# A change to a kernel

A Trainium2 kernel in Tile for eight cores. Each change is traced through the code before it is run; then its result is given, and at the end why.

## The inputs

From the reference program:

~~~python
kernel_name = 'mk_macaron_d1_jaxref_r8_4f45bb'
~~~

The reference program's inputs, by name, type and shape, before any split over the cores:

~~~text
L0_attn_x: bfloat16 [8, 1024, 128]
L0_attn_time_decay: bfloat16 [128]
L0_attn_time_first: bfloat16 [128]
L0_attn_time_mix_k: bfloat16 [1, 1, 128]
L0_attn_time_mix_v: bfloat16 [1, 1, 128]
L0_attn_time_mix_r: bfloat16 [1, 1, 128]
L0_attn_Wk: bfloat16 [128, 128]
L0_attn_Wv: bfloat16 [128, 128]
L0_attn_Wr: bfloat16 [128, 128]
L0_attn_Wo: bfloat16 [128, 128]
L0_ffn_Wq: bfloat16 [128, 512]
L0_ffn_Wkv: bfloat16 [128, 1024]
L0_ffn_Ws: bfloat16 [128, 8]
L0_ffn_Wo: bfloat16 [8, 64, 128]
L0_ffn_bo: bfloat16 [8, 128]
~~~

## The kernel

This version passes the check below.

~~~python
from concourse import bass, mybir
F32 = mybir.dt.float32
BF = mybir.dt.bfloat16
ACT = mybir.ActivationFunctionType
ALU = mybir.AluOpType
LN_S = 5.545177444479562
def input_shard_spec():
    return {"L0_attn_x": (("core_a", "core_b", "hbm"), None, None)}
class Eng:
    def __init__(self, k, key, eng):
        self.k, self.key, self.eng = k, key, eng
    def __getattr__(self, op):
        f = getattr(self.eng, op)
        def call(*a, **kw):
            self.k.clock(self.key, op, a, kw)
            return f(*a, **kw)
        return call
class K:
    def __init__(self, tc, ins, outs, pools):
        self.tc, self.nc, self.ins, self.outs = tc, tc.nc, ins, outs
        self.const, self.work, self.big, self.psS, self.psA, self.psO = pools
        self.uid = 0
        nc = self.nc
        self.V, self.A, self.L, self.T = (Eng(self, k, e) for k, e in (("V", nc.vector), ("A", nc.scalar), ("L", nc.gpsimd), ("T", nc.tensor)))
        self.free = dict.fromkeys("VALT", 0.0)
        self.ready, self.last, self.owner = {}, {}, {}
        self.rings = {}
        self.gens = []
        self.done = set()
    def cost(self, key, op, out, reads):
        n = 1
        for d in out.shape[1:]:
            n *= d
        psum = any(x.space != out.space or "PS" in str(x.space) for x in reads + [out])
        wide = max(mybir.dt.size(x.dtype) if hasattr(mybir.dt, "size") else (2 if x.dtype == BF else 4) for x in reads + [out])
        ptr = sum(1 for x in reads if len(x.shape) == 2 and x.shape[1] == 1)
        if key == "T":
            return max(n / 2.0, 32)
        if key == "A":
            return (51 if psum else 93) + n / 1.2 + 93 * ptr
        if key == "L":
            return 100 + 2.3 * n if op == "tensor_tensor" else 190 + 0.83 * n + 40 * ptr
        if "scan" in op:
            c = 2
        elif op == "reciprocal":
            c = 8
        elif psum:
            c = 1
        elif op == "tensor_scalar" or op == "tensor_copy":
            c = 0.25 if wide == 2 else 0.5
        else:
            c = 0.5 if wide == 2 and op == "tensor_tensor" else 1
        return 68 + n * c / 0.96 + 55 * ptr
    @staticmethod
    def key_of(x):
        return x.tensor.name
    def operands(self, a, kw):
        aps = [x for x in list(a) + list(kw.values()) if hasattr(x, "tensor")]
        out = kw.get("out", a[0] if a and hasattr(a[0], "tensor") else None)
        if out is None:
            out = aps[0]
        return out, [x for x in aps if x is not out]
    def start_time(self, key, out, reads):
        t = self.free[key]
        for x in reads:
            e = self.owner.get(x.tensor.name)
            t = max(t, self.ready.get(x.tensor.name, 0.0) + (60 if e == key else 220))
        return max(t, self.slot_time.get(out.tensor.name, 0.0))
    slot_time = {}
    def clock(self, key, op, a, kw):
        out, reads = self.operands(a, kw)
        t = self.start_time(key, out, reads) + self.cost(key, op, out, reads)
        self.free[key] = t
        for x in reads + [out]:
            n = x.tensor.name
            self.last[n] = max(self.last.get(n, 0.0), t)
        n = out.tensor.name
        self.ready[n] = t
        self.owner[n] = key
    def pick(self, engines, op, out, reads):
        best = min(engines, key=lambda e: self.start_time(e, out, reads) + self.cost(e, op, out, reads))
        return getattr(self, best)
    def copy(self, out, in_):
        e = self.pick("AV", "tensor_copy", out, [in_])
        (e.copy if e is self.A else e.tensor_copy)(out, in_)
    def ring_time(self, tag, bufs, ahead=0):
        r = self.rings.setdefault(tag, [])
        k = len(r) + ahead - bufs
        return self.last.get(r[k], 0.0) + 200 if 0 <= k < len(r) else 0.0
    def enter(self, tag, bufs, t):
        self.slot_time = dict(self.slot_time)
        self.slot_time[t.tensor.name] = self.ring_time(tag, bufs)
        self.rings[tag].append(t.tensor.name)
        return t
    def aux(self, shape, dtype=F32):
        self.uid += 1
        return self.enter("aux", 3, self.psA.tile(list(shape), dtype, name="aux%d" % self.uid, tag="aux"))
    def tmp(self, shape, dtype, tag, bufs=2):
        self.uid += 1
        return self.enter(tag, bufs, self.work.tile(list(shape), dtype, name="%s_%d" % (tag, self.uid), tag=tag, bufs=bufs))
    def mm(self, out, **kw):
        n = 1
        for d in kw["rhs"].shape[1:]:
            n *= d
        o = kw["rhs"]
        t = self.start_time("T", out, [kw["lhsT"], o]) + max(n / 2.0, 32)
        self.free["T"] = t
        for x in (out, kw["lhsT"], o):
            self.last[x.tensor.name] = max(self.last.get(x.tensor.name, 0.0), t)
        self.ready[out.tensor.name] = t
        self.owner[out.tensor.name] = "T"
        self.nc.tensor.matmul(out, **kw)
    def tp(self, out, in_, ident):
        self.clock("T", "transpose", (out, in_), {})
        self.nc.tensor.transpose(out, in_, ident)
    def setup(self):
        nc, ins, const = self.nc, self.ins, self.const
        P, G = "L0_attn_", "L0_ffn_"
        x0 = const.tile([128, 4, 2, 128], BF, name="x0")
        self.x0 = [x0[:, w] for w in range(4)]
        xv = ins[P + "x"][0].rearrange("(w p b) c -> p w b c", w=4, b=2)
        nc.sync.dma_start(out=x0[:, 0:1], in_=xv[:, 0:1])
        nc.sync.dma_start(out=x0[:, 1:4], in_=xv[:, 1:4])
        self.wkv = const.tile([128, 1024], BF, name="wkv")
        nc.sync.dma_start(out=self.wkv[:, 512:1024], in_=ins[G + "Wkv"][:, 512:1024])
        self.wq = const.tile([128, 512], BF, name="wq")
        self.ws = const.tile([128, 8], BF, name="ws")
        nc.scalar.dma_start(out=self.ws[:], in_=ins[G + "Ws"][:, :])
        nc.scalar.dma_start(out=self.wq[:], in_=ins[G + "Wq"][:, :])
        nc.scalar.dma_start(out=self.wkv[:, 0:512], in_=ins[G + "Wkv"][:, 0:512])
        nc.scalar.preload_act_table_set("natural_log_exp_and_others")
        self.ident = const.tile([128, 128], BF, name="ident")
        nc.gpsimd.memset(self.ident[:], 0.0)
        nc.gpsimd.affine_select(
            out=self.ident[:], in_=self.ident[:], compare_op=ALU.not_equal, fill=1.0, base=0,
            pattern=[[-1, 128]], channel_multiplier=1)
        self.epsb = const.tile([128, 1], F32, name="epsb")
        nc.gpsimd.memset(self.epsb[:], 1e-5)
        self.tie = const.tile([128, 8, 2], F32, name="tie")
        nc.gpsimd.iota(self.tie[:], pattern=[[-1, 8], [0, 2]], base=0, channel_multiplier=0,
                       allow_small_or_imprecise_dtypes=True)
        nc.gpsimd.tensor_scalar(out=self.tie[:], in0=self.tie[:], scalar1=2.0 ** -21, scalar2=0.0, op0=ALU.mult, op1=ALU.add)
        self.ltri = const.tile([128, 128], BF, name="ltri")
        nc.gpsimd.memset(self.ltri[:], 0.0)
        nc.gpsimd.affine_select(
            out=self.ltri[:], in_=self.ltri[:], compare_op=ALU.is_ge, fill=1.0, base=0,
            pattern=[[-1, 128]], channel_multiplier=1)
        self.ones = const.tile([128, 128], BF, name="ones")
        nc.gpsimd.memset(self.ones[:], 1.0)
        self.iota2 = const.tile([128, 128, 2], BF, name="iota2")
        nc.gpsimd.iota(self.iota2[:], pattern=[[1, 128], [0, 2]], base=0, channel_multiplier=0,
                       allow_small_or_imprecise_dtypes=True)
        self.iotap = const.tile([128, 1], F32, name="iotap")
        nc.gpsimd.iota(self.iotap[:], pattern=[[0, 1]], base=0, channel_multiplier=1,
                       allow_small_or_imprecise_dtypes=True)
        self.vaug = [[self.big.tile([128, 8, 65], BF, name="vaug%d_%d" % (f, j)) for j in range(8)] for f in range(2)]
        for v in self.vaug[0] + self.vaug[1]:
            nc.gpsimd.memset(v[:, :, 64:65], 1.0)
        self.lnsb = const.tile([128, 1], F32, name="lnsb")
        nc.gpsimd.memset(self.lnsb[:], -LN_S)
        self.xnt2 = self.big.tile([128, 1025], BF, name="xnt2")
        nc.gpsimd.memset(self.xnt2[:, 0:1], 0.0)
        self.aa = self.big.tile([128, 1025], F32, name="aa")
        self.bb = self.big.tile([128, 1025], F32, name="bb")
        nc.gpsimd.memset(self.aa[:, 0:1], 0.0)
        nc.gpsimd.memset(self.bb[:, 0:1], 0.0)
    def setup_m(self):
        const = self.const
        wT = [const.tile([128, 4, 128], BF, name="wT%d" % a) for a in range(2)]
        for a, w in enumerate((self.wq, self.wkv)):
            yield (w,)
            pt = self.aux((128, 4, 128), BF)
            for hp in range(4):
                self.tp(pt[:, hp, :], w[:, hp * 128:hp * 128 + 128], self.ident[:])
            self.copy(wT[a][:], pt[:])
        self.M = [const.tile([128, 4, 128], BF, name="M%d" % hb) for hb in range(2)]
        yield (wT[1],)
        for hb in range(2):
            pm = self.psS.tile([128, 512], F32, name="pm%d" % hb, tag="S")
            s = slice(64 * hb, 64 * hb + 64)
            for hp in range(4):
                self.mm(pm[:, 128 * hp:128 * hp + 128], lhsT=wT[0][s, hp, :], rhs=wT[1][s, hp, :], start=True, stop=True)
            self.copy(self.M[hb][:].rearrange("p a b -> p (a b)"), pm[:])
    def setup_late(self):
        nc, ins, const = self.nc, self.ins, self.const
        V, A, L = self.V, self.A, self.L
        P, G = "L0_attn_", "L0_ffn_"
        self.wof = const.tile([128, 4, 128], BF, name="wof")
        nc.sync.dma_start(out=self.wof[:], in_=ins[G + "Wo"].rearrange("(a b) d e -> (b d) a e", b=2))
        boB = const.tile([16, 128], BF, name="boB")
        nc.sync.dma_start(out=boB[:], in_=ins[G + "bo"][:, :].unsqueeze(1).to_broadcast([8, 2, 128]))
        self.boblk = const.tile([16, 2, 128], BF, name="boblk")
        m2 = const.tile([16, 8, 2], F32, name="m2")
        nc.gpsimd.memset(m2[:], 0.0)
        nc.gpsimd.affine_select(
            out=m2[:], in_=m2[:], compare_op=ALU.not_equal, fill=1.0, base=0,
            pattern=[[-2, 8], [-1, 2]], channel_multiplier=1)
        sel2 = const.tile([16, 2], F32, name="sel2")
        V.tensor_reduce(out=sel2[:], in_=m2[:].rearrange("p h i -> p i h"), axis=mybir.AxisListType.X, op=ALU.add)
        for i in range(2):
            L.tensor_scalar(out=self.boblk[:, i, :], in0=boB[:], scalar1=sel2[:, i:i + 1], scalar2=0.0,
                                    op0=ALU.mult, op1=ALU.add)
        def col(name, ap):
            raw = const.tile([128, 1], BF, name=name + "_b")
            nc.sync.dma_start(out=raw[:], in_=ap)
            t = const.tile([128, 1], F32, name=name)
            L.tensor_copy(t[:], raw[:])
            return t
        td = col("td", ins[P + "time_decay"].rearrange("(p o) -> p o", o=1))
        self.u = col("tf", ins[P + "time_first"].rearrange("(p o) -> p o", o=1))
        mix = {n: col("mix" + n, ins[P + "time_mix_" + n].rearrange("a b (p o) -> p (a b o)", o=1)) for n in "kvr"}
        self.ew = const.tile([128, 1], F32, name="ew")
        A.activation(self.ew[:], td[:], ACT.Exp)
        A.activation(self.ew[:], self.ew[:], ACT.Exp, scale=-1.0)
        self.eu = const.tile([128, 1], F32, name="eu")
        A.activation(self.eu[:], self.u[:], ACT.Exp)
        yield ()
        self.A_, self.B_ = {}, {}
        pt = self.aux((128, 4, 128), BF)
        for k, (n, nm) in enumerate((("k", "Wk"), ("v", "Wv"), ("r", "Wr"), ("o", "Wo"))):
            raw = const.tile([128, 128], BF, name="raw" + n)
            nc.sync.dma_start(out=raw[:], in_=ins[P + nm][:, :])
            self.tp(pt[:, k, :], raw[:], self.ident[:])
        yield ()
        wt = const.tile([128, 4, 128], BF, name="wt")
        V.tensor_copy(wt[:], pt[:])
        self.wot = wt[:, 3, :]
        for k, n in enumerate("kvr"):
            om = const.tile([128, 1], F32, name="om" + n)
            L.tensor_scalar(out=om[:], in0=mix[n][:], scalar1=-1.0, scalar2=1.0, op0=ALU.mult, op1=ALU.add)
            for d, s in ((self.A_, mix[n]), (self.B_, om)):
                d[n] = const.tile([128, 128], BF, name="AB%s%d" % (n, d is self.A_))
                L.tensor_scalar(out=d[n][:], in0=wt[:, k, :], scalar1=s[:], scalar2=0.0, op0=ALU.mult, op1=ALU.add)
            yield ()
    def layernorm(self, X, xn, engines="VAL"):
        V, A = self.V, self.A
        n = 2 * len(X)
        yield tuple(X)
        st = self.tmp([128, n, 6], F32, "st%d" % n)
        for k in range(n):
            V.bn_stats(st[:, k, :], X[k // 2][:, k % 2, :])
        sm, df, qq, rs, nb = (self.tmp([128, n], F32, t + str(n)) for t in ("sm", "df", "qq", "rs", "nb"))
        V.tensor_tensor(out=df[:], in0=st[:, :, 1], in1=st[:, :, 4], op=ALU.subtract)
        V.tensor_tensor(out=qq[:], in0=st[:, :, 2], in1=st[:, :, 5], op=ALU.add)
        V.tensor_tensor(out=sm[:], in0=st[:, :, 1], in1=st[:, :, 4], op=ALU.add)
        V.tensor_tensor(out=df[:], in0=df[:], in1=df[:], op=ALU.mult)
        V.scalar_tensor_tensor(out=qq[:], in0=df[:], scalar=32.0, in1=qq[:], op0=ALU.mult, op1=ALU.add)
        yield (qq,)
        A.activation(rs[:], qq[:], ACT.Ln, bias=self.epsb[:], scale=1.0 / 128)
        A.activation(rs[:], rs[:], ACT.Exp, scale=-0.5)
        yield (rs,)
        V.scalar_tensor_tensor(out=nb[:], in0=sm[:], scalar=-0.5, in1=rs[:], op0=ALU.mult, op1=ALU.mult)
        for k in range(n):
            o, i = xn[k // 2][:, k % 2, :], X[k // 2][:, k % 2, :]
            e = self.pick(engines, "tensor_scalar", o, [i, rs[:, k:k + 1], nb[:, k:k + 1]])
            if e is A:
                A.activation(o, i, ACT.Identity, bias=nb[:, k:k + 1], scale=rs[:, k:k + 1])
            else:
                e.tensor_scalar(out=o, in0=i, scalar1=rs[:, k:k + 1], scalar2=nb[:, k:k + 1], op0=ALU.mult, op1=ALU.add)
    def transposed(self, xn):
        pt = self.aux((128, 2, 128), BF)
        for b in range(2):
            self.tp(pt[:, b, :], xn[:, b, :], self.ident[:])
        return pt
    def ffn_alloc(self, f):
        big = self.big
        s = type("F", (), {})()
        s.f = f
        s.xn = [big.tile([128, 2, 128], BF, name="xn%d_%d" % (f, w)) for w in range(4)]
        s.xnT = [big.tile([128, 2, 128], BF, name="xnT%d_%d" % (f, w)) for w in range(4)]
        s.v = self.vaug[f]
        s.scr = [self.nc.dram_tensor("scr%d_%d" % (f, w), [32, 128], BF) for w in range(4)]
        s.wpt, s.posB, s.wB, s.sel, s.G, s.selT, s.O, s.P = {}, {}, {}, {}, {}, {}, {}, {}
        return s
    def ffn_keys(self, s, w):
        yield (s.xn[w],)
        pt = self.transposed(s.xn[w])
        self.copy(s.xnT[w][:], pt[:])
    def ffn_v(self, s, w):
        for b in range(2):
            yield (s.xnT[w],)
            pv = self.aux((128, 8, 64))
            self.mm(pv[:].rearrange("p h d -> p (h d)"), lhsT=s.xnT[w][:, b, :], rhs=self.wkv[:, 512:1024], start=True, stop=True)
            self.copy(s.v[2 * w + b][:, :, 0:64], pv[:])
    def ffn_gate(self, s, w):
        nc, V, A = self.nc, self.V, self.A
        yield (s.xnT[w],)
        pl = self.aux((128, 2, 8))
        for b in range(2):
            self.mm(pl[:, b, :], lhsT=s.xnT[w][:, b, :], rhs=self.ws[:], start=True, stop=True)
        l = self.tmp([128, 8, 2], F32, "l")
        V.tensor_tensor(out=l[:], in0=pl[:].rearrange("p i h -> p h i"), in1=self.tie[:], op=ALU.add)
        top = self.tmp([128, 2, 8], F32, "top")
        for b in range(2):
            V.max(top[:, b, :], l[:, :, b])
        mask = self.tmp([128, 8, 2], BF, "mask")
        V.tensor_tensor(out=mask[:], in0=l[:], in1=top[:, :, 2].unsqueeze(1).to_broadcast([128, 8, 2]), op=ALU.is_ge)
        off = self.tmp([128, 8, 2], F32, "off")
        V.tensor_scalar(out=off[:], in0=mask[:], scalar1=-256.0, scalar2=256.0, op0=ALU.mult, op1=ALU.add)
        sg = self.tmp([128, 8, 2], F32, "sg")
        A.activation(sg[:], l[:], ACT.Exp, scale=-1.0)
        yield (mask,)
        pp = self.aux((128, 8, 2))
        self.mm(pp[:], lhsT=self.ltri[:], rhs=mask[:].rearrange("p h i -> p (h i)"), start=True, stop=False)
        self.mm(pp[:, :, 1], lhsT=self.ones[:], rhs=mask[:, :, 0], start=False, stop=True)
        wp = self.tmp([128, 2, 8, 2], BF, "wp")
        V.tensor_tensor(out=wp[:, 1], in0=pp[:], in1=off[:], op=ALU.add)
        s.sel[w] = []
        for a in range(2):
            sel = self.tmp([128, 4, 128, 2], BF, "sel%d" % a, 4)
            s.sel[w].append(sel)
            V.tensor_tensor(
                out=sel[:], in0=self.iota2[:].unsqueeze(1).to_broadcast([128, 4, 128, 2]),
                in1=wp[:, 1, 4 * a:4 * a + 4].unsqueeze(2).to_broadcast([128, 4, 128, 2]), op=ALU.is_equal)
        self.done.add(("g", s.f, w))
        yield (sel,)
        V.tensor_scalar(out=sg[:], in0=sg[:], scalar1=1.0, scalar2=None, op0=ALU.add)
        V.reciprocal(sg[:], sg[:])
        V.scalar_tensor_tensor(out=wp[:, 0], in0=sg[:], scalar=0.5, in1=mask[:], op0=ALU.mult, op1=ALU.mult)
        yield (wp,)
        pwt = self.aux((32, 128), BF)
        self.tp(pwt[:], wp[:].rearrange("p a h b -> p (a h b)"), self.ident[:])
        wpt = s.wpt[w] = self.tmp([32, 128], BF, "wpt", 5)
        V.tensor_copy(wpt[:], pwt[:])
        scr = s.scr[w]
        nc.sync.dma_start(out=scr[:, :], in_=wpt[:])
        s.posB[w] = self.tmp([128, 8, 256], BF, "posB", 4)
        nc.sync.dma_start(
            out=s.posB[w][:], in_=scr[16:32, :].rearrange("(o h b) t -> o h (b t)", o=1, h=8).to_broadcast([128, 8, 256]))
        s.wB[w] = self.tmp([128, 4, 256], BF, "wB", 4)
        for hb in range(2):
            nc.sync.dma_start(
                out=s.wB[w][64 * hb:64 * hb + 64],
                in_=scr[0:16, :].rearrange("(o a c b) t -> o c a (b t)", o=1, c=2, b=2)[:, hb].to_broadcast([64, 4, 256]))
        self.ready[s.posB[w].tensor.name] = self.ready[wpt.tensor.name] + 6000
        yield (s.posB[w],)
        s.selT[w] = self.tmp([128, 8, 256], BF, "selT", 4)
        V.tensor_scalar(out=s.selT[w][:], in0=s.posB[w][:], scalar1=self.iotap[:], scalar2=None, op0=ALU.is_equal)
    def ffn_query(self, s, w):
        while ("g", s.f, w) not in self.done:
            yield None
        xns = []
        for a in range(2):
            yield (s.sel[w][a],)
            x = self.tmp([128, 4, 128], BF, "xns%d" % a, 2)
            xns.append(x)
            px = self.aux((128, 4, 128))
            for b in range(2):
                self.mm(px[:], lhsT=s.xn[w][:, b, :], rhs=s.sel[w][a][:, :, :, b], start=(b == 0), stop=(b == 1))
            self.copy(x[:], px[:])
        G = []
        for a in range(2):
            yield (xns[a],) + tuple(self.M)
            Gs = self.tmp([128, 4, 128], BF, "G%d" % a, 4)
            pg = self.aux((128, 4, 128))
            for k in range(4):
                h = 4 * a + k
                self.mm(pg[:, k, :], lhsT=self.M[h % 2][:, h // 2, :], rhs=xns[a][:, k, :], start=True, stop=True)
            self.copy(Gs[:], pg[:])
            G.append(Gs)
        s.G[w] = G
    def ffn_scores(self, s, w, j):
        Pm = []
        for a in range(2):
            S = self.enter("S", 3, self.psS.tile([128, 512], F32, name="S%d_%d_%d_%d" % (s.f, w, j, a), tag="S"))
            self.mm(S[:], lhsT=s.xnT[j // 2][:, j % 2, :], rhs=s.G[w][a][:].rearrange("p h t -> p (h t)"), start=True, stop=True)
            P = self.tmp([128, 4, 128], BF, "Pm%d" % a, 16)
            self.A.activation(P[:].rearrange("p h t -> p (h t)"), S[:], ACT.Exp, scale=0.125)
            Pm.append(P)
        s.P[w, j] = Pm
    def ffn_values(self, s, w, j, k):
        Pm = s.P.pop((w, j))
        if k == 0:
            s.O[w] = self.enter("O", 1, self.psO.tile([128, 2, 512], F32, name="O%d_%d" % (s.f, w), tag="O"))
        for h in range(8):
            self.mm(s.O[w][:, h // 4, 65 * (h % 4):65 * (h % 4) + 65], lhsT=Pm[h // 4][:, h % 4, :], rhs=s.v[j][:, h, :],
                    start=(k == 0 and h % 4 == 0), stop=(k == 7), skip_group_check=True)
    def ffn_finish(self, s, w, X, xout):
        V = self.V
        yield (s.O[w],)
        O = s.O[w][:, :, 0:260].rearrange("p a (h d) -> p a h d", d=65)
        rc = self.tmp([128, 2, 4], F32, "rc")
        V.reciprocal(rc[:], O[:, :, :, 64])
        on = self.tmp([128, 2, 4, 64], BF, "on")
        V.tensor_tensor(out=on[:], in0=O[:, :, :, 0:64], in1=rc[:].unsqueeze(3).to_broadcast([128, 2, 4, 64]), op=ALU.mult)
        while w not in s.selT:
            yield None
        yield (on, s.selT[w])
        oT = []
        for a in range(2):
            o = self.tmp([128, 2, 256], BF, "oT%d" % a)
            pc = self.aux((128, 2, 256))
            for k in range(2):
                for hb in range(2):
                    h = 4 * a + 2 * k + hb
                    self.mm(pc[64 * hb:64 * hb + 64, k, :], lhsT=on[:, a, 2 * k + hb, :], rhs=s.selT[w][:, h, :], start=True, stop=True)
            V.tensor_tensor(out=o[:], in0=pc[:], in1=s.wB[w][:, 2 * a:2 * a + 2], op=ALU.mult)
            oT.append(o)
        yield (oT[1],)
        py = self.aux((128, 2, 128))
        self.mm(py[:], lhsT=s.wpt[w][0:16, :], rhs=self.boblk[:], start=True, stop=False, skip_group_check=True)
        for b in range(2):
            for hp in range(4):
                self.mm(py[:, b, :], lhsT=oT[hp // 2][:, hp % 2, 128 * b:128 * b + 128], rhs=self.wof[:, hp, :],
                        start=False, stop=(hp == 3), skip_group_check=True)
        V.tensor_tensor(out=xout[w][:], in0=py[:], in1=X[w][:], op=ALU.add)
    def rwkv(self, X, xn, xout, w):
        V, A = self.V, self.A
        N = 256
        t0 = 256 * w
        xt = self.xnt2
        yield (xn,)
        pt = self.transposed(xn)
        self.copy(xt[:, 1 + t0:1 + t0 + N].rearrange("c (p b) -> c b p", b=2), pt[:])
        yield (xt,)
        def project(n, o):
            self.mm(o, lhsT=self.A_[n][:], rhs=xt[:, 1 + t0:1 + t0 + N], start=True, stop=False)
            self.mm(o, lhsT=self.B_[n][:], rhs=xt[:, t0:t0 + N], start=False, stop=True)
        pk, pr = self.aux((128, 2, N)), self.aux((128, N))
        project("k", pk[:, 0, :])
        project("v", pk[:, 1, :])
        project("r", pr[:])
        E, Gk, er, Ev, Gv, den, num = (self.tmp([128, N], F32, t) for t in ("E", "Gk", "er", "Ev", "Gv", "den", "num"))
        A.activation(E[:], pk[:, 0, :], ACT.Exp)
        A.activation(er[:], pr[:], ACT.Exp, scale=-1.0)
        V.tensor_tensor(out=Ev[:], in0=E[:], in1=pk[:, 1, :], op=ALU.mult)
        yield (Ev,)
        aa, bb = self.aa, self.bb
        for o, i in ((Gk, E), (Gv, Ev)):
            self.pick("VL", "tensor_scalar", o[:], [i[:]]).tensor_scalar(out=o[:], in0=i[:], scalar1=self.eu[:], scalar2=0.0, op0=ALU.mult, op1=ALU.add)
        for acc, d in ((bb, E), (aa, Ev)):
            V.tensor_tensor_scan(out=acc[:, 1 + t0:1 + t0 + N], data0=self.ew[:].to_broadcast([128, N]), data1=d[:],
                                 initial=acc[:, t0:t0 + 1] if w else 0.0, op0=ALU.mult, op1=ALU.add)
        L = V if w == 3 else self.L
        L.tensor_tensor(out=den[:], in0=Gk[:], in1=bb[:, t0:t0 + N], op=ALU.add)
        V.scalar_tensor_tensor(out=den[:], in0=er[:], scalar=1.0, in1=den[:], op0=ALU.add, op1=ALU.mult)
        L.tensor_tensor(out=num[:], in0=Gv[:], in1=aa[:, t0:t0 + N], op=ALU.add)
        yield (den,)
        A.activation(den[:], den[:], ACT.Ln, scale=2.0 ** -8)
        A.activation(den[:], den[:], ACT.Exp, scale=-1.0, bias=self.lnsb[:])
        yield (den,)
        rw = self.tmp([128, N], BF, "rw")
        V.tensor_tensor(out=rw[:], in0=num[:], in1=den[:], op=ALU.mult)
        yield (rw,)
        po = self.aux((128, 2, 128))
        rwv = rw[:].rearrange("c (p b) -> c b p", b=2)
        for b in range(2):
            self.mm(po[:, b, :], lhsT=rwv[:, b, :], rhs=self.wot, start=True, stop=True)
        V.tensor_tensor(out=xout[w][:], in0=po[:], in1=X[w][:], op=ALU.add)
    def spawn(self, rank, *gens):
        def run():
            for g in gens:
                if callable(g):
                    g()
                else:
                    yield from g
        g = run()
        e = [rank, len(self.gens), g, 0.0]
        self.gens.append(e)
        self.advance(e)
        return e
    def advance(self, e):
        try:
            need = next(e[2])
        except StopIteration:
            self.gens.remove(e)
            return
        if need is None:
            e[3] = None
        else:
            e[3] = max([self.ready.get(x.tensor.name, 0.0) + 150 for x in need] + [0.0])
    def run(self):
        nc, tc, big = self.nc, self.tc, self.big
        self.setup()
        for x, t in ((self.x0[0], 2300), (self.ws, 2800), (self.wq, 4800), (self.wkv, 5200)):
            self.ready[x.tensor.name] = t
        tile = lambda n, dt: [big.tile([128, 2, 128], dt, name="%s_%d" % (n, w)) for w in range(4)]
        x1, x2, x3, xnr = tile("x1", F32), tile("x2", F32), tile("x3", BF), tile("xnr", BF)
        f0, f1 = self.ffn_alloc(0), self.ffn_alloc(1)
        done, mark = self.done, lambda *k: (lambda: self.done.add(k))
        every = [big.tile([128, 8, 256], BF, name="every%d" % w) for w in range(4)]
        ov = self.outs[0].rearrange("r (w p b) c -> p w r (b c)", w=4, b=2)
        with tc.collective(replica_groups=[list(range(8))], shared_outs=[e[:] for e in every], sems=4) as cc:
            def send(w):
                cc.remote_dma_broadcast_einops(every[w][:], x3[w][:].rearrange("p b c -> p (b c)"), remote_sem=cc.sems[w],
                                               repeat="R p f -> S p R f")
                cc.wait_inc(cc.sems[w], 16, acquire=[every[w][:]])
                nc.sync.dma_start(out=ov[:, w], in_=every[w][:])
            def mix(w):
                self.spawn(w, self.ffn_finish(f0, w, self.x0, x1), self.layernorm([x1[w]], [xnr[w]]), self.rwkv(x1, xnr[w], x2, w),
                           self.layernorm([x2[w]], [f1.xn[w]]), self.ffn_keys(f1, w), mark("k", 1, w), lambda: after_keys(w))
            def after_keys(w):
                self.spawn(4 + w if w < 3 else 3, self.ffn_gate(f1, w))
                self.spawn(5 + w, self.ffn_v(f1, w), mark("v", 1, w))
                self.spawn(5 + w, self.ffn_query(f1, w), mark("q", 1, w))
            def fronts(w):
                self.spawn(4 + w, self.ffn_keys(f0, w), mark("k", 0, w), self.ffn_v(f0, w), mark("v", 0, w))
                self.spawn(8 + w, self.ffn_keys_wait(f0, w), self.ffn_gate(f0, w))
                self.spawn(6 + w, self.ffn_query(f0, w), mark("q", 0, w))
            self.spawn(0, self.layernorm([self.x0[0]], [f0.xn[0]], "VA"), self.ffn_keys(f0, 0), mark("k", 0, 0), self.ffn_gate(f0, 0))
            self.spawn(0, self.ffn_query(f0, 0), mark("q", 0, 0))
            self.spawn(1, self.setup_m())
            self.spawn(2, self.ffn_keys_wait(f0, 0), self.ffn_v(f0, 0), mark("v", 0, 0))
            self.spawn(3, self.layernorm(self.x0[1:], f0.xn[1:], "L"), *[(lambda w=w: fronts(w)) for w in (1, 2, 3)])
            self.spawn(20, self.wait("v", 0, 3), self.setup_late())
            steps = {(s.f, w): list(range(8)) for s in (f0, f1) for w in range(4)}
            fs = (f0, f1)
            cur, count = (0, 0), 0
            end = {0: mix, 1: lambda w: self.spawn(w, self.ffn_finish(f1, w, x2, x3), lambda: send(w))}
            now = 0.0
            while steps or self.gens or cur is not None:
                now = max(now, self.free["T"])
                nxt = []
                ring = self.ring_time("aux", 3)
                best = None
                for e in sorted(self.gens, key=lambda e: (e[0], e[1])):
                    if e[3] is None:
                        self.advance(e)
                        if e in self.gens and e[3] is None:
                            continue
                        if e not in self.gens:
                            best = "again"
                            break
                    t = max(e[3], ring)
                    if t <= now + 50:
                        best = e
                        break
                    nxt.append(t)
                if best == "again":
                    continue
                if best is not None:
                    self.advance(best)
                    continue
                if cur is not None:
                    f, w = cur
                    s = fs[f]
                    cand = [(j, max(self.ready[p.tensor.name] + 200 for p in s.P[w2, j])) for (w2, j) in s.P if w2 == w and ("v", f, j // 2) in done]
                    cand = [(j, max(t, self.ready.get(s.v[j].tensor.name, 0) + 200, self.ring_time("O", 1) if count == 0 else 0)) for j, t in cand]
                    go = [j for j, t in cand if t <= now + 50]
                    if go:
                        self.ffn_values(s, w, go[0], count)
                        count += 1
                        if count == 8:
                            end[f](w)
                            count = 0
                            cur = (f, w + 1) if w < 3 else ((1, 0) if f == 0 else None)
                        continue
                    nxt += [t for j, t in cand]
                held = len(f0.P) + len(f1.P)
                go = None
                for (f, w), js in sorted(steps.items()):
                    if ("q", f, w) not in done or held >= (15 if (f, w) == cur else 12):
                        continue
                    s = fs[f]
                    for j in js:
                        if ("k", f, j // 2) not in done:
                            continue
                        t = max([self.ready[g.tensor.name] + 200 for g in s.G[w]] + [self.ready[s.xnT[j // 2].tensor.name] + 200,
                                self.ring_time("S", 3), self.free["A"] - 1500])
                        if t <= now + 50:
                            go = (f, w, j)
                            break
                        nxt.append(t)
                    if go:
                        break
                if go:
                    f, w, j = go
                    self.ffn_scores(fs[f], w, j)
                    steps[f, w].remove(j)
                    if not steps[f, w]:
                        del steps[f, w]
                    continue
                if not nxt and not self.gens and cur is None and not steps:
                    break
                now = max(now + 20, min(nxt)) if nxt else now + 100
                self.free["T"] = max(self.free["T"], now)
                if now > 1e6:
                    raise RuntimeError("stuck: %s %s %s" % (steps, cur, [(e[0], e[3]) for e in self.gens]))
    def wait(self, *key):
        while key not in self.done:
            yield None
    def ffn_keys_wait(self, s, w):
        yield from self.wait("k", s.f, w)
def kernel(tc, ins, outs):
    with (
        tc.sbuf_pool(name="const", bufs=1) as const,
        tc.sbuf_pool(name="work", bufs=1) as work,
        tc.sbuf_pool(name="big", bufs=1) as big,
        tc.psum_pool(name="psS", bufs=3) as psS,
        tc.psum_pool(name="psA", bufs=3) as psA,
        tc.psum_pool(name="psO", bufs=1) as psO,
    ):
        K(tc, ins, outs, (const, work, big, psS, psA, psO)).run()
~~~

## The check

Each version is built for the chip and then run in the instruction-level simulator with its race detector on. The run must end, and the outputs must be finite and agree with the reference within bounds. A version can fail by a data race, a semaphore race, a deadlock, NaN or inf, wrong values, a read of memory that it has not written, or a refusal by the build. The simulator fills memory that was never written with NaN and refuses most reads of bytes that still belong to an earlier tile. Tile gives a tile its slot at its first write; tiles of one tag take their slots in the order in which the code first writes them, while other ready work may be reordered; a deadlock over slots is found when the kernel is built.

## Change 1, to the kernel above

~~~diff
--- before.py
+++ after.py
@@ -120,22 +120,22 @@
         self.x0 = [x0[:, w] for w in range(4)]
         xv = ins[P + "x"][0].rearrange("(w p b) c -> p w b c", w=4, b=2)
         nc.sync.dma_start(out=x0[:, 0:1], in_=xv[:, 0:1])
-        nc.sync.dma_start(out=x0[:, 1:4], in_=xv[:, 1:4])
         self.wkv = const.tile([128, 1024], BF, name="wkv")
-        nc.sync.dma_start(out=self.wkv[:, 512:1024], in_=ins[G + "Wkv"][:, 512:1024])
         self.wq = const.tile([128, 512], BF, name="wq")
         self.ws = const.tile([128, 8], BF, name="ws")
-        nc.scalar.dma_start(out=self.ws[:], in_=ins[G + "Ws"][:, :])
-        nc.scalar.dma_start(out=self.wq[:], in_=ins[G + "Wq"][:, :])
-        nc.scalar.dma_start(out=self.wkv[:, 0:512], in_=ins[G + "Wkv"][:, 0:512])
         nc.scalar.preload_act_table_set("natural_log_exp_and_others")
+        nc.sync.dma_start(out=self.ws[:], in_=ins[G + "Ws"][:, :])
+        nc.sync.dma_start(out=self.wq[:], in_=ins[G + "Wq"][:, :])
+        nc.sync.dma_start(out=self.wkv[:, 0:512], in_=ins[G + "Wkv"][:, 0:512])
+        nc.sync.dma_start(out=x0[:, 1:4], in_=xv[:, 1:4])
+        nc.sync.dma_start(out=self.wkv[:, 512:1024], in_=ins[G + "Wkv"][:, 512:1024])
         self.ident = const.tile([128, 128], BF, name="ident")
         nc.gpsimd.memset(self.ident[:], 0.0)
         nc.gpsimd.affine_select(
             out=self.ident[:], in_=self.ident[:], compare_op=ALU.not_equal, fill=1.0, base=0,
             pattern=[[-1, 128]], channel_multiplier=1)
-        self.epsb = const.tile([128, 1], F32, name="epsb")
-        nc.gpsimd.memset(self.epsb[:], 1e-5)
+        self.ln2 = const.tile([128, 1], F32, name="ln2")
+        nc.gpsimd.memset(self.ln2[:], 0.6931471805599453)
         self.tie = const.tile([128, 8, 2], F32, name="tie")
         nc.gpsimd.iota(self.tie[:], pattern=[[-1, 8], [0, 2]], base=0, channel_multiplier=0,
                        allow_small_or_imprecise_dtypes=True)
@@ -187,19 +187,10 @@
         P, G = "L0_attn_", "L0_ffn_"
         self.wof = const.tile([128, 4, 128], BF, name="wof")
         nc.sync.dma_start(out=self.wof[:], in_=ins[G + "Wo"].rearrange("(a b) d e -> (b d) a e", b=2))
-        boB = const.tile([16, 128], BF, name="boB")
-        nc.sync.dma_start(out=boB[:], in_=ins[G + "bo"][:, :].unsqueeze(1).to_broadcast([8, 2, 128]))
         self.boblk = const.tile([16, 2, 128], BF, name="boblk")
-        m2 = const.tile([16, 8, 2], F32, name="m2")
-        nc.gpsimd.memset(m2[:], 0.0)
-        nc.gpsimd.affine_select(
-            out=m2[:], in_=m2[:], compare_op=ALU.not_equal, fill=1.0, base=0,
-            pattern=[[-2, 8], [-1, 2]], channel_multiplier=1)
-        sel2 = const.tile([16, 2], F32, name="sel2")
-        V.tensor_reduce(out=sel2[:], in_=m2[:].rearrange("p h i -> p i h"), axis=mybir.AxisListType.X, op=ALU.add)
-        for i in range(2):
-            L.tensor_scalar(out=self.boblk[:, i, :], in0=boB[:], scalar1=sel2[:, i:i + 1], scalar2=0.0,
-                                    op0=ALU.mult, op1=ALU.add)
+        nc.gpsimd.memset(self.boblk[:], 0.0)
+        for b in range(2):
+            nc.sync.dma_start(out=self.boblk[b:16:2, b, :], in_=ins[G + "bo"][:, :])
         def col(name, ap):
             raw = const.tile([128, 1], BF, name=name + "_b")
             nc.sync.dma_start(out=raw[:], in_=ap)
@@ -232,31 +223,23 @@
                 d[n] = const.tile([128, 128], BF, name="AB%s%d" % (n, d is self.A_))
                 L.tensor_scalar(out=d[n][:], in0=wt[:, k, :], scalar1=s[:], scalar2=0.0, op0=ALU.mult, op1=ALU.add)
             yield ()
-    def layernorm(self, X, xn, engines="VAL"):
+    def layernorm(self, X, xn, engines="L"):
         V, A = self.V, self.A
         n = 2 * len(X)
         yield tuple(X)
         st = self.tmp([128, n, 6], F32, "st%d" % n)
+        mv = self.tmp([128, n, 2], F32, "mv%d" % n)
         for k in range(n):
             V.bn_stats(st[:, k, :], X[k // 2][:, k % 2, :])
-        sm, df, qq, rs, nb = (self.tmp([128, n], F32, t + str(n)) for t in ("sm", "df", "qq", "rs", "nb"))
-        V.tensor_tensor(out=df[:], in0=st[:, :, 1], in1=st[:, :, 4], op=ALU.subtract)
-        V.tensor_tensor(out=qq[:], in0=st[:, :, 2], in1=st[:, :, 5], op=ALU.add)
-        V.tensor_tensor(out=sm[:], in0=st[:, :, 1], in1=st[:, :, 4], op=ALU.add)
-        V.tensor_tensor(out=df[:], in0=df[:], in1=df[:], op=ALU.mult)
-        V.scalar_tensor_tensor(out=qq[:], in0=df[:], scalar=32.0, in1=qq[:], op0=ALU.mult, op1=ALU.add)
-        yield (qq,)
-        A.activation(rs[:], qq[:], ACT.Ln, bias=self.epsb[:], scale=1.0 / 128)
-        A.activation(rs[:], rs[:], ACT.Exp, scale=-0.5)
+        for k in range(n):
+            V.bn_aggr(mv[:, k, :], st[:, k, :])
+        rs = self.tmp([128, n], F32, "rs%d" % n)
+        self.L.tensor_scalar(out=rs[:], in0=mv[:, :, 1], scalar1=1e-5, scalar2=-0.5, op0=ALU.add, op1=ALU.pow)
         yield (rs,)
-        V.scalar_tensor_tensor(out=nb[:], in0=sm[:], scalar=-0.5, in1=rs[:], op0=ALU.mult, op1=ALU.mult)
         for k in range(n):
             o, i = xn[k // 2][:, k % 2, :], X[k // 2][:, k % 2, :]
-            e = self.pick(engines, "tensor_scalar", o, [i, rs[:, k:k + 1], nb[:, k:k + 1]])
-            if e is A:
-                A.activation(o, i, ACT.Identity, bias=nb[:, k:k + 1], scale=rs[:, k:k + 1])
-            else:
-                e.tensor_scalar(out=o, in0=i, scalar1=rs[:, k:k + 1], scalar2=nb[:, k:k + 1], op0=ALU.mult, op1=ALU.add)
+            e = self.pick(engines, "tensor_scalar", o, [i, rs[:, k:k + 1], rs[:, k:k + 1]])
+            e.tensor_scalar(out=o, in0=i, scalar1=mv[:, k, 0:1], scalar2=rs[:, k:k + 1], op0=ALU.subtract, op1=ALU.mult)
     def transposed(self, xn):
         pt = self.aux((128, 2, 128), BF)
         for b in range(2):
@@ -296,9 +279,9 @@
         mask = self.tmp([128, 8, 2], BF, "mask")
         V.tensor_tensor(out=mask[:], in0=l[:], in1=top[:, :, 2].unsqueeze(1).to_broadcast([128, 8, 2]), op=ALU.is_ge)
         off = self.tmp([128, 8, 2], F32, "off")
-        V.tensor_scalar(out=off[:], in0=mask[:], scalar1=-256.0, scalar2=256.0, op0=ALU.mult, op1=ALU.add)
+        self.L.tensor_scalar(out=off[:], in0=mask[:], scalar1=-256.0, scalar2=256.0, op0=ALU.mult, op1=ALU.add)
         sg = self.tmp([128, 8, 2], F32, "sg")
-        A.activation(sg[:], l[:], ACT.Exp, scale=-1.0)
+        A.activation(sg[:], l[:], ACT.Exp, scale=-1.0, bias=self.ln2[:])
         yield (mask,)
         pp = self.aux((128, 8, 2))
         self.mm(pp[:], lhsT=self.ltri[:], rhs=mask[:].rearrange("p h i -> p (h i)"), start=True, stop=False)
@@ -314,9 +297,8 @@
                 in1=wp[:, 1, 4 * a:4 * a + 4].unsqueeze(2).to_broadcast([128, 4, 128, 2]), op=ALU.is_equal)
         self.done.add(("g", s.f, w))
         yield (sel,)
-        V.tensor_scalar(out=sg[:], in0=sg[:], scalar1=1.0, scalar2=None, op0=ALU.add)
-        V.reciprocal(sg[:], sg[:])
-        V.scalar_tensor_tensor(out=wp[:, 0], in0=sg[:], scalar=0.5, in1=mask[:], op0=ALU.mult, op1=ALU.mult)
+        self.L.tensor_scalar(out=sg[:], in0=sg[:], scalar1=2.0, scalar2=-1.0, op0=ALU.add, op1=ALU.pow)
+        self.L.tensor_tensor(out=wp[:, 0], in0=sg[:], in1=mask[:], op=ALU.mult)
         yield (wp,)
         pwt = self.aux((32, 128), BF)
         self.tp(pwt[:], wp[:].rearrange("p a h b -> p (a h b)"), self.ident[:])
@@ -382,7 +364,11 @@
         rc = self.tmp([128, 2, 4], F32, "rc")
         V.reciprocal(rc[:], O[:, :, :, 64])
         on = self.tmp([128, 2, 4, 64], BF, "on")
-        V.tensor_tensor(out=on[:], in0=O[:, :, :, 0:64], in1=rc[:].unsqueeze(3).to_broadcast([128, 2, 4, 64]), op=ALU.mult)
+        last = s.f == 1 and w == 3
+        for a in ((0, 1), (1, 2)) if last else ((0, 2),):
+            a = slice(*a)
+            n = a.stop - a.start
+            V.tensor_tensor(out=on[:, a], in0=O[:, a, :, 0:64], in1=rc[:, a].unsqueeze(3).to_broadcast([128, n, 4, 64]), op=ALU.mult)
         while w not in s.selT:
             yield None
         yield (on, s.selT[w])
@@ -394,7 +380,12 @@
                 for hb in range(2):
                     h = 4 * a + 2 * k + hb
                     self.mm(pc[64 * hb:64 * hb + 64, k, :], lhsT=on[:, a, 2 * k + hb, :], rhs=s.selT[w][:, h, :], start=True, stop=True)
-            V.tensor_tensor(out=o[:], in0=pc[:], in1=s.wB[w][:, 2 * a:2 * a + 2], op=ALU.mult)
+            if last and a:
+                raw = self.tmp([128, 2, 256], BF, "raw", 1)
+                self.A.copy(raw[:], pc[:])
+                V.tensor_tensor(out=o[:], in0=raw[:], in1=s.wB[w][:, 2:4], op=ALU.mult)
+            else:
+                V.tensor_tensor(out=o[:], in0=pc[:], in1=s.wB[w][:, 2 * a:2 * a + 2], op=ALU.mult)
             oT.append(o)
         yield (oT[1],)
         py = self.aux((128, 2, 128))
@@ -487,8 +478,8 @@
                 cc.wait_inc(cc.sems[w], 16, acquire=[every[w][:]])
                 nc.sync.dma_start(out=ov[:, w], in_=every[w][:])
             def mix(w):
-                self.spawn(w, self.ffn_finish(f0, w, self.x0, x1), self.layernorm([x1[w]], [xnr[w]]), self.rwkv(x1, xnr[w], x2, w),
-                           self.layernorm([x2[w]], [f1.xn[w]]), self.ffn_keys(f1, w), mark("k", 1, w), lambda: after_keys(w))
+                self.spawn(w, self.ffn_finish(f0, w, self.x0, x1), self.layernorm([x1[w]], [xnr[w]], "VL" if w == 3 else "L"), self.rwkv(x1, xnr[w], x2, w),
+                           self.layernorm([x2[w]], [f1.xn[w]], "VL" if w == 3 else "L"), self.ffn_keys(f1, w), mark("k", 1, w), lambda: after_keys(w))
             def after_keys(w):
                 self.spawn(4 + w if w < 3 else 3, self.ffn_gate(f1, w))
                 self.spawn(5 + w, self.ffn_v(f1, w), mark("v", 1, w))
@@ -497,7 +488,7 @@
                 self.spawn(4 + w, self.ffn_keys(f0, w), mark("k", 0, w), self.ffn_v(f0, w), mark("v", 0, w))
                 self.spawn(8 + w, self.ffn_keys_wait(f0, w), self.ffn_gate(f0, w))
                 self.spawn(6 + w, self.ffn_query(f0, w), mark("q", 0, w))
-            self.spawn(0, self.layernorm([self.x0[0]], [f0.xn[0]], "VA"), self.ffn_keys(f0, 0), mark("k", 0, 0), self.ffn_gate(f0, 0))
+            self.spawn(0, self.layernorm([self.x0[0]], [f0.xn[0]], "VL"), self.ffn_keys(f0, 0), mark("k", 0, 0), self.ffn_gate(f0, 0))
             self.spawn(0, self.ffn_query(f0, 0), mark("q", 0, 0))
             self.spawn(1, self.setup_m())
             self.spawn(2, self.ffn_keys_wait(f0, 0), self.ffn_v(f0, 0), mark("v", 0, 0))
~~~

### Trace

1. Hunks in diff order.
 - `setup`: the three weight DMAs move from `nc.scalar` to `nc.sync`, behind `x0[:, 0:1]`. `x0[:, 1:4]` and the upper half of `wkv` go last. `epsb` becomes `ln2`, [128,1] F32.
 - `setup_late`: `boB`, `m2` and `sel2` go. `boblk` [16,2,128] is memset on GpSimd and filled by two DMAs with partition step 2.
 - `layernorm`: hand statistics become `bn_aggr` into the new tag `mv%d`, an add/pow on GpSimd into `rs%d`, then subtract/mult. Tags `sm`, `df`, `qq`, `nb` go. The default engine string is "L".
 - `ffn_gate`: `off`, the second `sg` step and `wp[:, 0]` move to GpSimd. `sg` gets bias `ln2`.
 - `mix` and the first spawn get other engine strings.

2. DMA move. All four targets are still written in full: `x0[:, 0:1]` with `x0[:, 1:4]`, `wkv` 0:512 with 512:1024, `wq` and `ws`. The readers are in generators spawned after `self.setup()`, so every write comes first in program order and Tile adds the completion waits. `self.ready` holds guessed times only; a wrong guess costs time. Closed.

3. Is `epsb` still read anywhere? Its only reader was `bias=self.epsb[:]` in the old `layernorm`, which is gone. `ln2` is memset in `setup` before any gate runs. Closed.

4. Is `boblk` the same matrix? Formerly m2[p,h,i]=1 where p=2h+i, so sel2[p,i]=1 where p%2=i, and row p of `boB` is bo[p//2]. Row 5, for example: i=1 holds bo[2], i=0 holds zero. Now `boblk[b:16:2, b, :]` for b=1 covers rows 1,3,...,15, eight rows against bo's [8,128]; row 5 gets bo[2] at i=1. The rest keeps the memset zero. The lhsT rows are `wp[:, 0]` flattened as 2h+b, which agrees.

5. Is the step-2 partition pattern legal? The Trainium skill's SBUF page asks one-row steps in dim 0 of compute engine operands; this is a DMA. Its DMA rule warns about later dims that step partitions; here only the leading dim does. The DMAs follow the memset on the same tile, so Tile orders the overwrite. The matmul reads `boblk[:]` from partition 0 with unit step. Closed.

6. `bn_aggr` values. The old code formed 32·df² + M2e + M2o and scaled by 1/128, so `st` holds count, mean and M2 for even and odd elements. `bn_aggr` on the six values of one k gives mean and variance in `mv[:, k, 0]` and `mv[:, k, 1]`. For n=6 the loop covers k=0..5 with X[0],X[0],X[1],X[1],X[2],X[2]. Every byte of `mv` is written before `mv[:, :, 1]` is read. Then (var+1e-5)^-0.5 and (x−mean)·rs, the same normalisation.

7. Engine legality. GpSimd operands `mv`, `rs`, x0, x1, x2 and xn are all in SBUF; nothing on L touches PSUM. Scalars are [128,1] F32, both of one dtype. Whether pow is accepted on GpSimd the Trainium skill does not say; no printed line refuses it. The pool instructions work on the same 128 partitions each, so each core reads its own rows, and Tile places semaphores besides. `pick` with "L" or "VL" returns an engine that has `tensor_scalar`; "A" is no longer passed to `layernorm`, so dropping the activation branch is harmless.

8. Could `mv2`, with two slots, deadlock because its reads come after `yield (rs,)`? A third `layernorm` could write `mv2` while the first is suspended. The first one's remaining reads need only `mv`, `rs`, X and the fixed `xn` tile, none of which waits for a new slot. Those reads are ready work and can be scheduled while the third write waits. The mix generators are also started eight value steps apart. No cycle.

9. Gate values. Activation gives exp(−l+ln 2)=2e^−l. Then (2e^−l+2)^−1 = 0.5/(1+e^−l), the old 0.5·sigmoid. Multiplying by `mask` gives the same `wp[:, 0]`. `off` is the same formula on another engine. `wp[:, 1]` is written by V and `wp[:, 0]` by L: different bytes, and the transpose reads both later with tracked dependencies. `sg` in place on L is an elementwise same-pattern update.

10. Is `mask` or `off` released too soon? V reads `off` in `wp[:, 1]` and L reads `mask` in the last product. Both are tracked readers in tags with two slots, and the yields stand where they stood. Closed.

11. `ffn_finish`, non-last: a=slice(0,2), n=2, the old shapes. Last: slices 0:1 and 1:2 give [128,1,4,64] for output, O and the broadcast `rc`. Together they write all of `on`. The variable `a` is rebound by `for a in range(2)`.

12. Last half: a=1, `raw` [128,2,256] BF is written in full by `self.A.copy(raw[:], pc[:])`; ScalarE may read PSUM and writes SBUF. V multiplies it with `wB[w][:, 2:4]`, equal to 2a:2a+2. `raw` is allocated once in the kernel, so its single slot never waits. One extra BF copy touches a quarter of the last FFN's query groups, and the output is stored in BF anyway. ScalarE's read follows the matmuls into `pc` by dependency; `pc` and `raw` both start at partition 0 in the copy.

13. Space, with 32-byte padding. const before: 16640; `boB` 256, `m2` 64 and `sel2` 32 leave: 16288. big: vaug 16·1056=16896, xnt2 2080, aa and bb 8256, x1 and x2 8192, x3 and xnr 4096, xn and xnT 8192, every 16384: 64096. work before: small tags 1792 including 640 for the layernorm scalars, sel 16384, wpt 1280, posB 16384, wB 8192, selT 16384, xns 4096, G 8192, Pm 32768, rc 64, on 2048, oT 4096, seven rwkv tags 14336, rw 1024: 127040. After: 640 becomes rs 128 + mv2 64 + mv6 128 = 320, and `raw` adds 1024: 127744. The total goes from 207776 to 208128. The Trainium skill's SBUF page gives about 208 KiB, so about 4700 bytes remain. It fits.

14. PSUM is unchanged: S 3 banks, aux 3, O 2, which makes 8. The changed time model alters emission order, but `held` still caps Pm at 15 of 16 slots, and the `done` marks still gate the readers. Collective semaphores are untouched.

15. Weighing. No access lacks a writer, the algebra agrees in `boblk`, layernorm and gate, and the space closes with about 4700 bytes left. The riskiest new access is the stepped DMA into `boblk` over the memset, closed by `self.boblk[b:16:2, b, :]` keeping the step in dim 0. The remaining doubts are pow on GpSimd and a shifted emission order. The forecast is a pass.

Verdict before the run: it passes the check (chance of passing: 84 in 100).

### Result

The version was refused by the build.

~~~text
AssertionError: tensor_scalar on nc.gpsimd: op0=add and op1=pow must each be one of bypass, add, subtract, mult, max, min, is_equal, is_gt, is_ge, is_le, is_lt, the Pool engine's TENSOR_SCALAR op set (neuron-cc: NCC_IXCG966 "Instruction engine check failed (Pool)"; a bit-vector op pair is a Vector-engine-only form there, NCC_IBIR766). not_equal and the bit-vector ops run on nc.vector.tensor_scalar; divide, pow, mod and abs_max on neither engine's tensor_scalar
~~~

## Trying a fix

The message refuses a GpSimd `tensor_scalar` with `op0=add` and `op1=pow`: pow is outside the Pool op set, and neither engine's `tensor_scalar` has it. Step 7 raised that doubt but let it pass. Change 1 wrote the pair twice: in `layernorm`, with 1e-5 and -0.5 into `rs`, and in `ffn_gate`, with 2.0 and -1.0 into `sg`. The message prints no scalars, but the first gate follows `layernorm` of `x0[0]`, so `layernorm` is traced first; the `sg` line would be refused next. Moving either to `nc.vector` cures nothing. A repair must supply (var+1e-5)^-0.5 and 1/(2+2e^-l). GpSimd keeps both additions; `Ln` then `Exp` at scale -0.5, as before the change, give the root, and `V.reciprocal` the quotient. `bn_aggr` and the `ln2` bias stay.

~~~diff
--- before.py
+++ after.py
@@ -235,5 +235,7 @@
             V.bn_aggr(mv[:, k, :], st[:, k, :])
         rs = self.tmp([128, n], F32, "rs%d" % n)
-        self.L.tensor_scalar(out=rs[:], in0=mv[:, :, 1], scalar1=1e-5, scalar2=-0.5, op0=ALU.add, op1=ALU.pow)
+        self.L.tensor_scalar(out=rs[:], in0=mv[:, :, 1], scalar1=1e-5, scalar2=1.0, op0=ALU.add, op1=ALU.mult)
+        A.activation(rs[:], rs[:], ACT.Ln)
+        A.activation(rs[:], rs[:], ACT.Exp, scale=-0.5)
         yield (rs,)
         for k in range(n):
@@ -298,5 +300,6 @@
         self.done.add(("g", s.f, w))
         yield (sel,)
-        self.L.tensor_scalar(out=sg[:], in0=sg[:], scalar1=2.0, scalar2=-1.0, op0=ALU.add, op1=ALU.pow)
+        self.L.tensor_scalar(out=sg[:], in0=sg[:], scalar1=2.0, scalar2=1.0, op0=ALU.add, op1=ALU.mult)
+        V.reciprocal(sg[:], sg[:])
         self.L.tensor_tensor(out=wp[:, 0], in0=sg[:], in1=mask[:], op=ALU.mult)
         yield (wp,)
~~~

Both pow uses are gone; add and mult are in the printed set, and the other changed GpSimd `tensor_scalar` lines use only subtract, mult and add. The updates of `rs` and `sg` are in place and ordered by Tile, and no tile is added, so the space total stays at 208128 bytes. Remaining risks are the mixed-dtype GpSimd `tensor_tensor` into `wp`, the stepped DMA into `boblk`, and a slot cycle from the new emission order. A pass is likelier than not. Chance of passing: 83 in 100.

The patched version passed the check.

The run confirms that the build accepts both split lines and that the outputs agree with the reference; the patched version was not run on a chip. It cures the fault, since no pow is left and the formulas give the same values up to rounding. It gives up part of the move to GpSimd: the root returns to ScalarE and the quotient to VectorE. The two hunks were tested only together, and no third place needs mending.

## Why change 1 failed

Both ops of a Pool `tensor_scalar` must belong to a closed set. The rule comes from the build's message. Before the change, every `tensor_scalar` that could go to GpSimd used mult and add, while `Ln` with `Exp` and `V.reciprocal` supplied the root and the quotient, so no `tensor_scalar` asked GpSimd for an op outside the set.

On a chip. The build refuses this version, so no program exists and nothing reaches a chip.

The trace in hindsight. Step 7 went wrong. It reached the deciding question, whether GpSimd accepts pow, wrote "no printed line refuses it", and let the absence of a refusal count as legality. Step 9 took the second pow, on `sg`, as algebra only and did not ask about its op. Step 15 named pow as a doubt but still forecast a pass.

The printed code gave a warning: no line before the change used pow, on GpSimd or on any other engine. A new ALU op there had no printed support, though the full list appears only in the message.

Step 12 is loose too. `raw` covers heads 4 to 7 in the last window, which is half of one window in four, an eighth of the last FFN's head and window pairs and not a quarter.

The algebra of steps 4, 6 and 9 holds, and the patched version passed with the `boblk`, `bn_aggr` and `ln2` lines untouched.

To carry over. When a `tensor_scalar` runs on GpSimd, or may be picked for it, check each of op0 and op1 against that engine's op set: here pow is refused, and the message bars it from VectorE's `tensor_scalar` too, while add and mult on GpSimd, with the root on ScalarE and the reciprocal on VectorE, were built and passed.
